# A change to a kernel

A Trainium2 kernel in raw Bass. Each change is traced through the code before it is run; then its result is given, and at the end why.

## The inputs

From the reference program:

~~~python
kernel_name = 'mk_adaln_attn_ffn_d2_seqx_r8_344e35'
~~~

The reference program's inputs, by name, type and shape:

~~~text
x: float32 [8, 128, 128]
cond_1024: float32 [8, 128]
L0_cond_router_W: float32 [256, 8]
L0_cond_router_bias: float32 [8]
L0_cond_w1: float32 [128, 256]
L0_cond_w3: float32 [128, 256]
L0_cond_w2: float32 [256, 128]
L0_cond_W1e: float32 [8, 128, 128]
L0_cond_W2e: float32 [8, 128, 128]
L0_attn_Win_f: float32 [512, 128]
L0_attn_convw_f: float32 [256, 4]
L0_attn_convb_f: float32 [256]
L0_attn_Wx_f: float32 [72, 256]
L0_attn_Wdt_f: float32 [256, 8]
L0_attn_bdt_f: float32 [256]
L0_attn_Alog_f: float32 [256, 32]
L0_attn_Dp_f: float32 [256]
L0_attn_Wout_f: float32 [128, 256]
L0_attn_ln_g_f: float32 [128]
L0_attn_ln_b_f: float32 [128]
L0_attn_Win_b: float32 [512, 128]
L0_attn_convw_b: float32 [256, 4]
L0_attn_convb_b: float32 [256]
L0_attn_Wx_b: float32 [72, 256]
L0_attn_Wdt_b: float32 [256, 8]
L0_attn_bdt_b: float32 [256]
L0_attn_Alog_b: float32 [256, 32]
L0_attn_Dp_b: float32 [256]
L0_attn_Wout_b: float32 [128, 256]
L0_attn_ln_g_b: float32 [128]
L0_attn_ln_b_b: float32 [128]
L0_attn_Wfuse: float32 [128, 256]
L0_attn_bfuse: float32 [128]
L0_cond2_Wx: float32 [128, 128]
L0_cond2_Wh: float32 [128, 128]
L0_cond2_b: float32 [128]
L0_ffn_weight: float32 [128, 128]
L1_cond_Wx: float32 [128, 512]
L1_cond_Wh: float32 [128, 512]
L1_cond_b: float32 [512]
L1_attn_Wr: float32 [128, 128]
L1_attn_Wk: float32 [128, 128]
L1_attn_Wv: float32 [128, 128]
L1_attn_Wo: float32 [128, 128]
L1_attn_decay: float32 [128]
L1_attn_ln_w: float32 [128]
L1_cond2_W1: float32 [128, 128]
L1_cond2_b1: float32 [128]
L1_cond2_W2: float32 [128, 128]
L1_cond2_b2: float32 [128]
L1_ffn_Wr: float32 [128, 8]
L1_ffn_router_bias: float32 [8]
L1_ffn_Wg: float32 [4, 128, 64]
L1_ffn_Wu: float32 [4, 128, 64]
L1_ffn_Wd: float32 [4, 64, 128]
L1_ffn_conv_w: float32 [4, 1, 128]
L1_ffn_conv_b: float32 [128]
~~~

## The kernel

This version passes the check below. Parts that the changes do not touch are left out, as marked.

~~~python
from contextlib import ExitStack
import concourse.bass as bass
from concourse import mybir
F32 = mybir.dt.float32
BF16 = mybir.dt.bfloat16
F16 = mybir.dt.float16
U32 = mybir.dt.uint32
ALU = mybir.AluOpType
ACT = mybir.ActivationFunctionType
AX_X = mybir.AxisListType.X
B, T, D = 8, 128, 128
N = B * T
HALF = N // 2
HB = B // 2
DI, NS, DC, DR = 256, 32, 4, 8
HS, E = 256, 8
G4 = 4
CH = 8
NCH = T // CH
# ... lines 20 to 27 stand in the diff
FAR = 1.0e24
def columns(parts):
    at, place = 0, {}
    for name, width in parts:
# ... lines 32 to 34 left out
MAMBA = [("WinuT", DI), ("WinzT", DI), ("taps", DC * DI), ("WxBD", 2 * BD), ("WxC", 2 * 3 * NS), ("WdtP", DI),
         ("WoutT", 2 * D), ("Alog", 2 * NS), ("convb", 2), ("bdt", 2), ("Dp", 2), ("ln_g", 1), ("ln_b", 1)]
PACK0, W0 = columns([("xT", N), ("condT", B), ("RWx", E), ("RWt", E), ("rbias", E), ("decay", 1),
                     ("w1", HS), ("w3", HS), ("w2", HS), ("W1e", E * 128), ("W2e", E * 128)])
PACK1, W1 = columns([(f"{n}_{d}", w) for d in "fb" for n, w in MAMBA]
                    + [("WfT", 2 * D), ("bfuse", 1), ("WxR", D), ("WhR", D), ("bR", 1), ("WqT", D),
                       ("WxL", 4 * D), ("WhL", 4 * D), ("bL", D), ("WrT", D), ("WkT", D), ("WvT", D),
                       ("WoT", D), ("ln_w", 1), ("C1T", D), ("C2T", D), ("cb1", 1), ("cb2", 1),
                       ("fWr", E), ("frb", E), ("Wg", 256), ("Wu", 256), ("Wd", 256), ("fcw", DC), ("fcb", 1)])
# ... lines 44 to 50 stand in the diff
        def sb(name, shape, dt=F32):
            return scopes[-1].enter_context(nc.sbuf_tensor(name, shape, dt))
        def sem(name):
            return ctx.enter_context(nc.semaphore(name))
        p0 = sb("p0", [128, W0])
        p1 = sb("p1", [128, W1])
        cf = sb("cf", [128, WF])
        cb = sb("cb", [128, WB], BF16)
        PS = ctx.enter_context(nc.psum_tensor("PS", [128, 8, 512], F32))
        def w(name):
            for src, place in ((p0, PACK0), (p1, PACK1), (cf, CONF), (cb, CONB)):
                if name in place:
                    a, b = place[name]
                    return src[:, a:b]
            raise KeyError(name)
        xT = w("xT")
        condT = w("condT")
        ident = w("ident")
        meanw = w("mean")
        pick32 = w("pick32")
# ... lines 71 to 74 left out
        Aneg = sb("Aneg", [128, 2, 2 * NS])
# ... lines 76 to 96 left out
        class Router:
            def __init__(self, name):
# ... lines 99 to 113 left out
                self.logits = sem(name + "_logits")
                self.scored = sem(name + "_scored")
                self.step = sem(name + "_step")
                self.turned = sem(name + "_turned")
                self.gates = sem(name + "_gates")
# ... lines 119 to 122 left out
            def dve(self, eng, bias, bank, multiply, consts):
                done = [0]
                def after(ins):
                    done[0] += 1
                    ins.then_inc(self.step, 1)
                    eng.wait_ge(self.step, done[0])
# ... lines 129 to 131 left out
                for t in range(8):
                    done[0] += 1
                    eng.max(self.top[:, t, :], self.sel[:, t, :]).then_inc(self.step, 1)
                eng.wait_ge(self.step, done[0])
                for t in range(8):
                    done[0] += 1
                    eng.max_index(self.idx[:, t, :], self.top[:, t, :], self.sel[:, t, :]).then_inc(self.step, 1)
                eng.wait_ge(self.step, done[0])
# ... lines 140 to 167 left out
            def pe_turn(self, eng, bank):
                n = 1 + 8 + 8 + 7 + 5 + 1 + 4
                eng.wait_ge(self.step, n)
# ... lines 171 to 175 left out
        loaded = {name: sem("loaded_" + name) for name in loads}
        prep_act = sem("prep_act")
        prep_dve = sem("prep_dve")
        prep_pe = sem("prep_pe")
        prep_pool = sem("prep_pool")
        f_mwo = sem("prep_wout_sums")
        pads = sem("pads")
# ... lines 183 to 194 left out
        prep_c2h = sem("prep_c2h")
        ones = sb("ones_", [128, 128])
        cw = sb("cond_weights", [128, B, E])
        f_cond = sem("cond_weighted")
        eps = sb("eps", [128, 3])
        scopes.append(ExitStack())
        uc = sb("uc", [128, 2, 2, HALF])
# ... lines 202 to 208 stand in the diff
        spv = sb("spv", [128, 2, HALF])
        spe = sb("spe", [128, 2, HALF])
        spl = sb("spl", [128, 2, HALF])
        spq = sb("spq", [128, 2, HALF])
        yz = sb("yz", [128, 2, HALF])
# ... lines 214 to 220 stand in the diff
                "dt", "dtu", "far"))
        k_yz, k_o, k_sq, k_cen, k_var, k_rstd, k_n, k_fuse, k_x1 = (
            sem("back_" + n) for n in ("yz", "o", "sq", "cen", "var", "rstd", "n", "fuse", "x1"))
        def seqs(ap):
            return ap.rearrange("p (b t) -> p b t", t=T)
# ... lines 226 to 228 left out
        def pos(eng, s, v):
            if v > 0:
                eng.wait_ge(s, v)
        def turn_bank(cf, m):
            if cf != 0:
                return PS[:, XB, :]
            return PS[:, 1 if 4 <= m < 8 or m in (13, 15) or m >= 19 else 0, :]
        def side_pe(eng, m, cb, cf):
            X = turn_bank(cf, m)
            if cf is not None:
                th, d = divmod(cf, 2)
                tag = "fb"[d]
                if m < 2 * DC:
                    h, k = divmod(m, DC)
                    if m == 0 and cf == 0:
                        eng.wait_ge(m_in, 1)
# ... lines 245 to 251 stand in the diff
                        eng.wait_ge(m_in, 2)
                    elif k == 0 and cf == 0:
                        eng.wait_ge(prep_act, PREP_ACTS)
                    elif k == 0:
                        eng.wait_ge(f_v, 2 * cf + 1)
                    mm = eng.matmul(X, w("taps_" + tag)[:, k * DI + h * 128:k * DI + (h + 1) * 128],
                                    uin[d][:, th * HB:(th + 1) * HB, k:k + T], start=(k == 0), stop=(k == DC - 1))
                    if k == DC - 1:
                        mm.then_inc(f_u, 1)
                elif m in (15, 17):
# ... lines 262 to 264 left out
                    elif h:
                        eng.wait_ge(f_z, 2 * cf + 1)
                    else:
                        eng.wait_ge(f_spv, 2 * cf + 2)
                    eng.matmul(X, w("WinzT_" + tag)[:, h * 128:(h + 1) * 128],
                               uin[d][:, th * HB:(th + 1) * HB, DC - 1:], start=True, stop=True).then_inc(f_zp, 1)
                elif m in (9, 10, 19, 20):
                    which, h = (0, m - 9) if m < 11 else (1, m - 19)
                    name, width = (("WxBD_", BD), ("WxC_", 3 * NS))[which]
                    if m == 9:
                        eng.wait_ge(f_uc, 2 * cf + 2)
                    elif m == 19:
                        eng.wait_ge(f_z, 2 * cf + (2 if cf else 1))
                    mm = eng.matmul(X[0:width, :], w(name + tag)[:, h * width:(h + 1) * width], uc[:, cf % 2, h, :],
# ... lines 279 to 297 stand in the diff
                               stop=True).then_inc(f_dtp, 1)
            if cb is not None:
                if m in (23, 24):
                    h = m - 23
                    if h == 0:
# ... lines 303 to 311 stand in the diff
                    if h:
                        mm.then_inc(k_o, 1)
                elif m == 25:
                    eng.wait_ge(k_sq, cb + 1)
                    eng.wait_ge(k_cen, cb + 1)
                    eng.matmul(X, meanw, sq[:, :], start=True, stop=True).then_inc(k_var, 1)
# ... lines 318 to 325 left out
        def side_act(eng, m, cb, cf):
            X = turn_bank(cf, m)
            if cf is not None:
                d, par = cf % 2, cf % 2
                if m == 1 and cf:
                    eng.preload_act_table_set("exp_and_others")
                elif m in (3, 7):
# ... lines 333 to 335 left out
                    eng.activation(th_[:, h, :], X, ACT.Tanh, scale=0.5, bias=cbh[:, d, h:h + 1]).then_inc(f_th, 1)
                    eng.activation(vu[:, h, :], X, ACT.Identity, bias=col("convb", d, h)).then_inc(f_v, 1)
                elif m in (15, 17):
# ... lines 339 to 341 left out
                    eng.activation(th_[:, h, :], X, ACT.Tanh, scale=0.5).then_inc(f_tz, 1)
                    if cf == 0 and h:
                        eng.preload_act_table_set("natural_log_exp_and_others")
                elif m in (10, 20):
                    which = (m - 10) // 10
# ... lines 347 to 358 stand in the diff
                    pos(eng, f_dt, 2 * cf)
                    eng.activation(spv[:, h, :], X, ACT.Identity, bias=col("bdt", d, h)).then_inc(f_spv, 1)
                elif m == 16:
                    eng.wait_ge(f_spv, 2 * cf + 2)
                    for h in range(2):
                        eng.activation(spl[:, h, :], spv[:, h, :], ACT.Abs).then_inc(f_abs, 1)
                if m in (17, 18):
                    h = m - 17
                    eng.wait_ge(f_abs, 2 * cf + h + 1)
                    eng.activation(spe[:, h, :], spl[:, h, :], ACT.Exp, scale=-1.0).then_inc(f_e, 1)
            if cf != 0 and m == (24 if cf is None else 18):
# ... lines 370 to 374 left out
            if cb is not None:
                if m == 24:
                    eng.wait_ge(k_o, cb + 1)
                    pos(eng, k_n, cb)
                    eng.activation(sq[:, :], X, ACT.Square).then_inc(k_sq, 1)
                    eng.activation(cen[:, :], X, ACT.Copy).then_inc(k_cen, 1)
                elif m == 25:
                    eng.wait_ge(k_var, cb + 1)
                    eng.activation(sd[:, :], X, ACT.Ln, bias=eps[:, 0:1]).then_inc(k_rstd, 1)
                elif m == 26:
                    eng.wait_ge(k_rstd, 2 * cb + 1)
                    eng.activation(sd[:, :], sd[:, :], ACT.Exp, scale=-0.5).then_inc(k_rstd, 1)
        def side_dve(eng, m, cb, cf):
            if cf is not None:
                par = cf % 2
# ... lines 390 to 395 left out
                elif m in (16, 18):
                    h = (m - 16) // 2
                    eng.wait_ge(f_tz, 2 * cf + h + 1)
                    eng.scalar_tensor_tensor(sz[:, par, h, :], th_[:, h, :], 1.0, turn_bank(cf, m - 1), ALU.add,
                                             ALU.mult).then_inc(f_z, 1)
                elif m in (19, 20):
                    h = m - 19
                    eng.wait_ge(f_e, 2 * cf + h + 1)
                    eng.tensor_scalar(spq[:, h, :], spe[:, h, :], 1.0, None, ALU.add).then_inc(f_q, 1)
# ... lines 405 to 407 left out
                elif 21 <= m < 27:
# ... lines 409 to 417 left out
                    else:
                        eng.wait_ge(f_dt, 2 * cf + h + 1)
                        eng.scalar_tensor_tensor(dtu[:, par, h, :], uc[:, par, h, :], 0.5, dt_[:, par, h, :],
                                                 ALU.mult, ALU.mult).then_inc(f_dtu, 1)
                        eng.wait_ge(f_dtu, 2 * cf + h + 1)
                        eng.memset(seqs(dt_[:, par, h, :])[:, :, 0:1], FAR).then_inc(f_far, 1)
            if cb is not None:
# ... lines 425 to 430 left out
                elif m == 31 and d == 1:
                    eng.wait_ge(k_fuse, th + 1)
                    dst = x1[:, :].rearrange("p (t b) -> p b t", b=B)[:, th * HB:(th + 1) * HB, :]
                    eng.scalar_tensor_tensor(dst, seqs(PS[:, XB, :]), bF[:, 0:1],
                                             seqs(xT[:, th * HALF:(th + 1) * HALF]), ALU.add, ALU.add)\
# ... lines 436 to 439 left out
        POOL_FRONT = 2 * 7 + 2
        POOL_BACK = POOL_FRONT + 2 * 3
        PREP_ACTS = 11
        scopes.append(ExitStack())
# ... lines 444 to 451 stand in the diff
        PER_UNIT, EARLY = 3, 16
        def moe_side(side, eng, j):
            if j >= SIDE_FROM:
# ... lines 455 to 457 left out
        def load_inputs(eng):
# ... lines 459 to 461 left out
            load(p0, pack0, PACK0, "xT", "decay", "tokens")
# ... lines 463 to 533 left out
        def moe_pe(eng):
            eng.wait_ge(pads, 1)
            eng.wait_ge(f_cond, 1)
            eng.matmul(PS[:, 0, 0:8 * E], ones[:, :], cw[:, :, :], start=True, stop=False,
                       skip_group_check=True)
# ... lines 539 to 542 left out
            def accumulate(j):
# ... lines 544 to 546 left out
                eng.matmul(PS[:, 6 + th, :], wt, mS[:, j % 2, :], start=(j == first[th]),
                           stop=(j == last[th]), skip_group_check=True).then_inc(m_acc, 1)
            def prepare(j):
# ... lines 550 to 558 left out
                elif j == PREP + 2:
                    eng.wait_ge(prep_dve, 2)
                    eng.wait_ge(prep_act, 8)
                    eng.matmul(PS[:, 1, 24:25], ones[:, :], asum[:, :], start=True, stop=True,
                               skip_group_check=True)
                    eng.wait_ge(prep_c2h, 1)
                    eng.matmul(PS[:, 1, 8:8 + B], w("C2T"), c2h[:, :], start=True, stop=True,
                               skip_group_check=True).then_inc(prep_pe, 1)
            eng.wait_ge(loaded["shared"], 16)
            for j, (th, kind, i) in enumerate(units):
# ... lines 569 to 584 left out
                else:
                    eng.matmul(PS[:, 4 + j % 2, :], w("pick8")[0:3 * E, i * 128:(i + 1) * 128],
                               r0.gT[:, th * HALF:(th + 1) * HALF], start=True, stop=True).then_inc(m_b, 1)
# ... lines 588 to 593 left out
        def moe_act(eng):
            def prepare(j):
                if j == PREP:
# ... lines 597 to 600 left out
                    for d, tag in enumerate("fb"):
                        eng.activation(Aneg[:, d, :], w("Alog_" + tag), ACT.Exp).then_inc(prep_act, 1)
# ... lines 603 to 622 left out
            eng.activation(sgd[:, :], w("decay"), ACT.Sigmoid).then_inc(prep_act, 1)
# ... lines 624 to 632 left out
        def moe_dve(eng):
# ... lines 634 to 648 left out
            def prepare():
# ... lines 650 to 652 left out
                for d, tag in enumerate("fb"):
                    eng.tensor_reduce(mwo[:, d, :], w("WoutT_" + tag).rearrange("p (h e) -> p h e", e=D), AX_X,
                                      ALU.add).then_inc(f_mwo, 1)
# ... lines 656 to 680 left out
            eng.tensor_tensor(cw[:, :, :], condT.unsqueeze(2).to_broadcast([128, B, E]),
                              w("RWt").unsqueeze(1).to_broadcast([128, B, E]), ALU.mult).then_inc(f_cond, 1)
            r0.dve(eng, w("rbias"), 1, multiply, loaded["consts"])
            for j in range(3, len(units)):
# ... lines 685 to 691 left out
                    prepare_rest()
                if j == last[0] + 1:
                    done(0)
# ... lines 695 to 858 stand in the diff
        scopes.pop().close()
        scopes.pop().close()
        hr = sb("hr", [128, N])
# ... lines 862 to 868 left out
        r_mm, r_h, r_ffn, r_x2 = (sem("rnn_" + n) for n in ("mm", "h", "ffn", "x2"))
        l_mm, l_g, l_v, l_c, l_o, l_t, l_h, l_hi, l_lo = (
            sem("lstm_" + n) for n in ("mm", "g", "v", "c", "o", "t", "h", "hi", "lo"))
# ... lines 872 to 874 left out
        l_cp = sem("lstm_cell_psum")
# ... lines 876 to 895 left out
        t_kv, t_r, t_k, t_v, t_kvs, t_car, t_cum, t_st, t_yy, t_sq, t_ms, t_n, t_y0, t_o, t_rb, t_at, t_x3, t_vv = (
            sem("tail_" + n) for n in ("kv_mm", "r", "k", "kv", "kvs", "carry", "cum", "state", "y", "sq", "ms",
                                       "newton", "guess", "wo", "rb", "attn", "x3", "v"))
        t_lg, t_tl, t_rt, t_tr, t_gT, t_gu, t_tg, t_m1, t_m2, t_pick, t_m3, t_acc, t_cv, t_pass, t_sum, t_res = (
            sem("tail_" + n) for n in ("logits", "tl", "route", "turned", "gT", "gu", "tg", "m1", "m2", "pick", "m3",
                                       "acc", "conv", "pass", "sum", "res"))
        t_dn, t_pass46, v_pad = sem("tail_den"), sem("tail_pass46"), sem("v_pad")
        stored = sem("stored")
# ... lines 904 to 914 left out
        def tail_pe(eng, p, k):
            i, S = p % 2, slice(p * PW, (p + 1) * PW)
            V = slice(PAD + p * PW, PAD + (p + 1) * PW)
            if k in (0, 1, 2):
# ... lines 919 to 925 left out
                eng.matmul(AB5[:, k * PW:(k + 1) * PW], w(("WrT", "WkT", "WvT")[k]), Hs[:, S], start=True, stop=True,
                           skip_group_check=True).then_inc(t_kv, 1)
            elif k == 9:
                eng.wait_ge(t_sq, p + 1)
                pos(eng, t_gT, p)
                eng.matmul(AB4[:, 128:129], sq2[i][:, :], meanw[:, 0:1], start=True, stop=True,
                           skip_group_check=True).then_inc(t_ms, 1)
# ... lines 933 to 935 left out
            elif k == 14:
                eng.wait_ge(t_n, NEWTON * (p + 1))
                eng.matmul(AB5[:, PW:2 * PW], rs[i][:, :].to_broadcast([128, 128]), ident, start=True, stop=True,
                           skip_group_check=True).then_inc(t_o, 1)
# ... lines 940 to 953 left out
            elif k == 26:
                eng.wait_ge(t_gT, p + 1)
                pos(eng, t_pass, p)
                for q, sel in enumerate((w("pickpair")[0:3 * E, 0:128], w("pickpair")[0:3 * E, 128:256],
                                         w("pick46")[0:3 * E, :], w("pick8")[0:3 * E, 7 * 128:8 * 128])):
                    mm = eng.matmul(AB6[:, q * PW:(q + 1) * PW], sel, gT2[i][:, :], start=True, stop=True,
                                    skip_group_check=True)
# ... lines 961 to 967 left out
        def tail_act(eng, p, k):
            i = p % 2
            if k == 0:
                eng.wait_ge(t_kv, 3 * p + 1)
                eng.activation(rr[i][:, :], AB5[:, 0:PW], ACT.Tanh, scale=0.5 / LIFT).then_inc(t_r, 1)
            elif k == 1:
                eng.wait_ge(t_kv, 3 * p + 2)
                eng.activation(kk[i][:, :], AB5[:, PW:2 * PW], ACT.Copy, scale=1.0 / (LIFT * LIFT)).then_inc(t_k, 1)
# ... lines 976 to 982 left out
            elif k == 14:
                eng.wait_ge(t_o, p + 1)
                eng.activation(rb[i][:, :], AB5[:, PW:2 * PW], ACT.Copy).then_inc(t_rb, 1)
            elif k == 17:
                eng.wait_ge(t_lg, p + 1)
                eng.activation(tl[i][:, :], AB4[:, 136:136 + E], ACT.Tanh, scale=0.5).then_inc(t_tl, 1)
            elif k == 22:
                eng.wait_ge(t_gu, p + 1)
                eng.activation(tg[i][:, :], AB7[:, 0:2 * PW], ACT.Tanh, scale=0.5).then_inc(t_tg, 1)
            elif k == 25:
                eng.wait_ge(t_tr, p + 1)
                eng.activation(gT2[i][:, :], PS[0:3 * E, 4, 192:256].bitcast(BF16), ACT.Copy).then_inc(t_gT, 1)
# ... lines 995 to 998 left out
        def tail_dve_slot(eng, p, k):
# ... lines 1000 to 1011 left out
            elif k == 4:
                eng.wait_ge(t_kvs, p + 1)
                if p:
                    eng.tensor_tensor(bt(kvs[i][:, :])[:, :, 0:1], bt(kvs[i][:, :])[:, :, 0:1],
                                      bt(cum[1 - i][:, :])[:, :, PT - 1:PT], ALU.add).then_inc(t_car, 1)
# ... lines 1017 to 1050 left out
            elif k == 20:
                route(8, eng.tensor_tensor(hs[i][:, :], ha[i][:, :], hb[i][:, :], ALU.add))
                route(9, eng.tensor_reduce(den2[i][:, :], hs[i][:, :], AX_X, ALU.add))
                eng.tensor_scalar(den2[i][:, :], den2[i][:, :], 2e-9, None, ALU.add).then_inc(t_dn, 1)
# ... lines 1055 to 1085 left out
        def tail_chain(eng, p, k):
# ... lines 1087 to 1104 left out
            elif k == 31:
# ... lines 1106 to 1110 left out
                eng.tensor_tensor(cva[i][:, :], cva[i][:, :], m7[i][:, :], ALU.add).then_inc(t_sum, 1)
# ... lines 1112 to 1137 left out
        with nc.Block() as block:
            @block.tensor
            def _(eng):
# ... lines 1141 to 1145 left out
                def rnn_step(t):
# ... lines 1147 to 1149 left out
                    eng.matmul(PS[:, RB[c % 2], s * B:(s + 1) * B], w("WhR"),
                               hr[:, (t - 1) * B:t * B] if t else condT, start=False, stop=True,
                               skip_group_check=True).then_inc(r_mm, 1)
# ... lines 1153 to 1160 left out
                def preload_bias(c):
# ... lines 1162 to 1164 left out
                    eng.matmul(gates(c), bL3[0:BR, :], w("gate_rows")[0:BR, :], start=True, stop=False,
                               skip_group_check=True)
# ... lines 1167 to 1171 left out
                def lstm_step(t):
# ... lines 1173 to 1179 left out
                    else:
                        for part, ready, weights in ((0, l_hi, (0, 1, 2)), (1, l_lo, (0, 1))):
                            eng.wait_ge(ready, t)
                            for i in weights:
                                for g in range(G4):
                                    mm = eng.matmul(into(g), Wh3[:, i, g * 128:(g + 1) * 128],
                                                    hp[:, (t - 1) % 2, part, :], start=False, stop=True,
                                                    skip_group_check=True)
# ... lines 1188 to 1209 left out
            def _(eng):
                for c in range(NCH + LAG):
                    for s in range(CH):
# ... lines 1213 to 1226 left out
                        if c >= LAG:
                            t = (c - LAG) * CH + s
                            eng.wait_ge(l_cp, t + 1)
                            eng.activation(tc[:, :], cell(c), ACT.Tanh, scale=0.5).then_inc(l_t, 1)
# ... lines 1231 to 1234 left out
            def _(eng):
                eng.memset(gt[:, 0, 4, :], 0.0).then_inc(l_c, 1)
                for c in range(NCH + LAG):
                    for s in range(CH):
                        if c >= LAG:
# ... lines 1240 to 1243 left out
                            eng.scalar_tensor_tensor(vv[:, :, :], cur[:, 0:2, :], 1.0, cur[:, 3:5, :],
                                                     ALU.add, ALU.mult).then_inc(l_v, 1)
                            eng.wait_ge(l_v, t + 1)
                            eng.scalar_tensor_tensor(cell(c), vv[:, 1, :], 0.5, vv[:, 0, :],
                                                     ALU.mult, ALU.add).then_inc(l_cp, 1)
                            eng.scalar_tensor_tensor(nxt[:, 4, :], vv[:, 1, :], 0.5, vv[:, 0, :],
                                                     ALU.mult, ALU.add).then_inc(l_c, 1)
# ... lines 1251 to 1261 left out
                        if s == 0 and 1 <= c <= NCH:
                            span = slice((c - 1) * CHB, c * CHB)
                            eng.wait_ge(r_ffn, c)
                            eng.tensor_tensor(x2[:, span], x1[:, span], PS[:, FB, 0:CHB], ALU.add).then_inc(r_x2, 1)
# ... lines 1266 to 1279 left out
def kernel(**inputs):
# ... lines 1281 to 1293 left out
    def blocks(m, rows=128):
        return m.reshape(-1, rows, m.shape[1]).transpose(1, 0, 2)
# ... lines 1296 to 1302 left out
    m0 = {
        "xT": x["x"].reshape(N, D).T, "condT": x["cond_1024"].T,
        "RWx": x["L0_cond_router_W"][0:D], "RWt": x["L0_cond_router_W"][D:], "rbias": row128(x["L0_cond_router_bias"]),
        "decay": x["L1_attn_decay"][:, None],
        "w1": x["L0_cond_w1"], "w3": x["L0_cond_w3"], "w2": blocks(x["L0_cond_w2"]),
        "W1e": x["L0_cond_W1e"].transpose(1, 0, 2), "W2e": x["L0_cond_W2e"].transpose(1, 0, 2),
    }
    m1 = {}
    for t in "fb":
        g = {k[len("L0_attn_"):-2]: v for k, v in x.items() if k.startswith("L0_attn_") and k.endswith("_" + t)}
        wx = g["Wx"].T
# ... lines 1314 to 1322 stand in the diff
    pairs = lambda m: m.transpose(1, 0, 2)
    m1.update({
        "WfT": blocks(x["L0_attn_Wfuse"].T), "bfuse": x["L0_attn_bfuse"][:, None],
        "WxR": x["L0_cond2_Wx"], "WhR": x["L0_cond2_Wh"], "bR": x["L0_cond2_b"][:, None],
        "WqT": x["L0_ffn_weight"].T, "WxL": x["L1_cond_Wx"], "WhL": x["L1_cond_Wh"],
        "bL": spaced(x["L1_cond_b"].reshape(G4, D)),
        "WrT": x["L1_attn_Wr"].T, "WkT": x["L1_attn_Wk"].T, "WvT": x["L1_attn_Wv"].T, "WoT": x["L1_attn_Wo"].T,
        "ln_w": x["L1_attn_ln_w"][:, None],
        "C1T": x["L1_cond2_W1"].T, "C2T": x["L1_cond2_W2"].T, "cb1": x["L1_cond2_b1"][:, None],
# ... lines 1332 to 1341 left out
    pick32 = np.zeros((96, NS, 128), np.float32)
    for n in range(NS):
        pick32[[n, NS + n, 2 * NS + n], n, :] = 1
    less = [-np.eye(3 * NS, dtype=np.float32) * (np.arange(3 * NS) >= i * NS) for i in (1, 2)]
    pick8 = np.zeros((3 * E, E, 128), np.float32)
    for e in range(E):
        pick8[[e, E + e, 2 * E + e], e, :] = 1
    pickpair = np.concatenate([pick8[:, e, 0:64] for e in range(4)], axis=1)
    mb = {"identb": eye, "pick32": pick32, "pick8": pick8, "pick46": pick8[:, 4] + pick8[:, 6], "pickpair": pickpair,
          "less_mid": less[0], "less_lo": less[1], "gate_rows": spaced(gate_rows.reshape(G4, -1))}
    arrays = {
        "pack0": packed(PACK0, W0, m0), "pack1": packed(PACK1, W1, m1), "conf": packed(CONF, WF, mf),
        "conb": packed(CONB, WB, mb).astype(ml_dtypes.bfloat16),
    }
# ... lines 1356 to 1362 stand in the diff
~~~

## The check

Each version is built for the chip and then run in the instruction-level simulator with its race detector on. The run must end, and the outputs must be finite and agree with the reference within bounds. A version can fail by a data race, a semaphore race, a deadlock, NaN or inf, wrong values, a read of memory that it has not written, or a refusal by the build. The simulator fills memory that was never written with NaN and refuses most reads of bytes that still belong to an earlier tile.

## Change 1, to the kernel above

~~~diff
--- before.py
+++ after.py
@@ -20,8 +20,7 @@
 CHB = CH * B
 PT = 16
 PW, PIECES = PT * B, T // PT
-QUIET, TURNS = 2, 10
-BD = 3 * NS + DR
+BD = 2 * NS + DR
 SLOTS = 32
 LIFT = 2.0 ** 14
 LN2 = 0.6931471805599453
@@ -44,7 +43,7 @@
 CONF, WF = columns([("iota8", E), ("ident", 128), ("mean", 128), ("iotat", T), ("gate_lift", 1)])
 CONB, WB = columns([("identb", 128), ("pick8", E * 128), ("less_mid", 3 * NS), ("less_lo", 3 * NS), ("pick46", 128),
                     ("gate_rows", G4 * CHB), ("pickpair", 256), ("pick32", NS * 128)])
-def build(nc, pack0, pack1, conf, conb, out):
+def build(nc, pack0, pack1, conf, conb, rows, out):
     ctx = ExitStack()
     with ctx:
         scopes = [ctx]
@@ -202,7 +201,7 @@
         sz = sb("sz", [128, 2, 2, HALF])
         dt_ = sb("dt", [128, 2, 2, HALF])
         dtu = sb("dtu", [128, 2, 2, HALF])
-        bc3 = sb("bc3", [96, 2, 2, HALF], BF16)
+        bc3 = sb("bc3", [96, 2, HALF], BF16)
         th_ = sb("th", [128, 2, HALF])
         vu = sb("vu", [128, 2, HALF])
         dtr = sb("dtr", [BD, HALF])
@@ -214,7 +213,8 @@
         cen = vu[:, 0, :]
         sq = th_[:, 0, :]
         sd = vu[:, 1, :]
-        YB, CB, BB, AB, XB = (0, 1), (2, 3), 4, (5, 6), 7
+        YB, CB, XB, AB = (0, 1), 2, 3, (4, 6)
+        rows_out = sem("rows_out")
         f_u, f_th, f_v, f_uc, f_zp, f_tz, f_z, f_bc, f_dtr, f_part, f_sub, f_dtp, f_spv, f_abs, f_e, f_ln, f_q, \
             f_dt, f_dtu, f_far = (sem("front_" + n) for n in (
                 "u", "th", "v", "uc", "zp", "tz", "z", "bc", "dtr", "part", "sub", "dtp", "spv", "abs", "e", "ln", "q",
@@ -245,7 +245,7 @@
                         eng.wait_ge(r0.scored, 1)
                         eng.wait_ge(prep_pool, POOL_FRONT)
                     elif m == 0:
-                        eng.wait_ge(f_part, 6 * cf)
+                        eng.wait_ge(f_part, 3 * cf)
                         pos(eng, k_rstd, 2 * (cf - 2))
                         pos(eng, k_x1, (cf - 2) // 2)
                         eng.wait_ge(m_rev if d else m_in, th + 1)
@@ -279,19 +279,15 @@
                                     start=(h == 0), stop=(h == 1), skip_group_check=True)
                     if h:
                         mm.then_inc(f_bc, 1)
-                elif m in (11, 12, 21, 22):
-                    which, i = (0, m - 11) if m < 13 else (1, m - 21)
-                    eng.wait_ge(f_part, 6 * cf + 3 * which + i + 1)
-                    if m == 11:
-                        eng.wait_ge(f_dtr, cf + 1)
-                    eng.matmul(X[0:96, :], w(("less_mid", "less_lo")[i])[0:96, :], bc3[:, cf % 2, which, :],
+                elif m in (21, 22):
+                    i = m - 21
+                    eng.wait_ge(f_part, 3 * cf + i + 1)
+                    eng.matmul(X[0:96, :], w(("less_mid", "less_lo")[i])[0:96, :], bc3[:, cf % 2, :],
                                start=False, stop=True, skip_group_check=True).then_inc(f_sub, 1)
                 elif m in (13, 14):
                     h = m - 13
-                    if h == 0:
+                    if h == 0 or cf == 0:
                         eng.wait_ge(f_dtr, cf + 1)
-                    if h == 0 or cf == 0:
-                        eng.wait_ge(f_part, 6 * cf + 3)
                     else:
                         eng.wait_ge(f_spv, 2 * cf + 1)
                     eng.matmul(X, w("WdtP_" + tag)[0:BD, h * 128:(h + 1) * 128], dtr[:, :], start=True,
@@ -303,9 +299,9 @@
                         eng.wait_ge(k_yz, 2 * cb + 2)
                         eng.wait_ge(prep_pool, POOL_BACK)
                         if cf is not None:
-                            eng.wait_ge(f_part, 6 * cf + 6)
+                            eng.wait_ge(f_part, 3 * cf + 3)
                         else:
-                            eng.wait_ge(f_part, 24)
+                            eng.wait_ge(f_part, 12)
                             eng.wait_ge(k_rstd, 2 * cb)
                             eng.wait_ge(k_x1, cb // 2)
                     mm = eng.matmul(X, WoC[:, cb % 2, h, :], yz[:, h, :], start=(h == 0), stop=(h == 1))
@@ -347,12 +343,13 @@
                     eng.wait_ge(f_bc, 2 * cf + which + 1)
                     if which == 0:
                         pos(eng, f_dtp, 2 * cf)
+                        pos(eng, rows_out, 16 * cf)
                         eng.activation(dtr[:, :], X[0:BD, :], ACT.Copy).then_inc(f_dtr, 1)
-                    eng.activation(bc3[:, par, which, :], X[0:96, :], ACT.Copy).then_inc(f_part, 1)
-                elif m in (11, 12, 21, 22):
-                    which, i = (0, m - 11) if m < 13 else (1, m - 21)
-                    eng.wait_ge(f_sub, 4 * cf + 2 * which + i + 1)
-                    eng.activation(bc3[:, par, which, :], X[0:96, :], ACT.Copy).then_inc(f_part, 1)
+                    else:
+                        eng.activation(bc3[:, par, :], X[0:96, :], ACT.Copy).then_inc(f_part, 1)
+                elif m in (21, 22):
+                    eng.wait_ge(f_sub, 2 * cf + m - 20)
+                    eng.activation(bc3[:, par, :], X[0:96, :], ACT.Copy).then_inc(f_part, 1)
                 elif m in (13, 14):
                     h = m - 13
                     eng.wait_ge(f_dtp, 2 * cf + h + 1)
@@ -444,8 +441,8 @@
         r0 = Router("r0")
         m_a, m_b, m_act, m_mul, m_acc, m_in, m_rev = (sem("moe_" + n)
                                                       for n in ("a", "b", "act", "mul", "acc", "in", "rev"))
-        mG = sb("mG", [128, 2, 512])
-        mS = sb("mS", [128, 2, 512])
+        mid = sb("mid", [128, 4, 512])
+        mG, mS = mid[:, 0:2, :], mid[:, 2:4, :]
         first = {th: min(j for j, u in enumerate(units) if u[0] == th) for th in range(2)}
         last = {th: max(j for j, u in enumerate(units) if u[0] == th) for th in range(2)}
         SIDE_FROM = last[0] + 2
@@ -695,164 +692,177 @@
                 if j == last[1]:
                     done(1)
                 moe_side(side_dve, eng, j)
-        Bsb = sb("Bsb", [128, 2, HALF])
-        dBu = sb("dBu", [128, 4, HALF])
-        hst = sb("hst", [128, 4, HALF])
-        hC = sb("hC", [128, 4, HALF])
-        s_b, s_c, s_bc, s_da, s_dbu, s_h, s_hc, s_y = (
-            sem("scan_" + n) for n in ("b", "c", "bcopy", "dA", "dBu", "h", "hC", "y"))
+        RING = 3
+        spent = p0[:, PACK0["W1e"][0]:PACK0["W2e"][1]].rearrange("p (r h t) -> p r h t", h=2, t=HALF)
+        midway = mid[:, :, :].rearrange("p (r h) t -> p r h t", h=2)
+        more = sb("ring", [128, 2, 2, HALF])
+        hCs = sb("hC", [128, RING, 2, HALF])
+        Brow = sb("Brow", [128, 4, HALF])
+        Crow = sb("Crow", [128, 2, HALF])
+        dBu = [midway[:, 0], midway[:, 1], more[:, 0]]
+        hst = [spent[:, 0], spent[:, 1], more[:, 1]]
+        hC = [hCs[:, i] for i in range(RING)]
+        b_in = [sem(f"rows_b{i}") for i in range(4)]
+        c_in = [sem(f"rows_c{i}") for i in range(2)]
+        s_c, s_da, s_dbu, s_h, s_hv, s_hp, s_y = (sem("scan_" + n) for n in ("c", "dA", "dBu", "h", "hC", "hC_pool", "y"))
         PASSES, ALL = 4, 4 * NS
-        def schedule(eng, step):
-            for c in range(PASSES):
-                for n in range(NS):
-                    if c < PASSES - 1 or not QUIET <= n < QUIET + 2 * TURNS:
-                        step(c, n, n % 2)
-                    elif n == QUIET:
-                        with eng.Fori(0, TURNS) as i:
-                            step(c, i * 2 + QUIET, QUIET % 2)
-                            step(c, i * 2 + (QUIET + 1), (QUIET + 1) % 2)
-        def at_least(eng, s, base, rel):
-            if not isinstance(rel, int):
-                eng.wait_ge(s, rel + base)
-            else:
-                pos(eng, s, base + rel)
-        def locate(c, n):
-            if not isinstance(n, int):
-                return c, n
-            g = c * NS + n
-            return (g // NS, g % NS) if g < ALL else None
+        lent = [g for g in range(ALL) if g % NS % 5 in (1, 3)]
+        kept = [g for g in range(ALL) if g not in lent]
+        def products(g):
+            return sum(k <= g for k in kept), sum(k <= g for k in lent)
+        def flat(ap):
+            return ap.rearrange("p h t -> p (h t)")
         def neighbours(c):
             return (c - 1 if c else None), (c + 1 if c + 1 < PASSES else None)
+        def product_done(eng, g):
+            if g >= 0:
+                v, q = products(g)
+                if g in lent:
+                    eng.wait_ge(s_hp, q)
+                else:
+                    eng.wait_ge(s_hv, v)
         with nc.Block() as block:
             @block.sync
             def _(eng):
                 load_inputs(eng)
+                def put_rows(c):
+                    eng.wait_ge(f_dtr, c + 1)
+                    eng.dma_start(rows[c % 2, :, :], dtr[0:2 * NS, :]).then_inc(rows_out, 16)
+                def fetch(g):
+                    c, n = divmod(g, NS)
+                    if n == 0:
+                        eng.wait_ge(rows_out, 16 * (c + 1))
+                    pos(eng, s_dbu, g - 3)
+                    eng.dma_start(Brow[:, g % 4, :], rows[c % 2, n, :].partition_broadcast(128))\
+                       .then_inc(b_in[g % 4], 16)
+                    if g in lent:
+                        j = lent.index(g)
+                        pos(eng, s_hp, j - 1)
+                        eng.dma_start(Crow[:, j % 2, :], rows[c % 2, NS + n, :].partition_broadcast(128))\
+                           .then_inc(c_in[j % 2], 16)
+                put_rows(0)
+                for g in range(ALL):
+                    fetch(g)
+                    if g % NS == 16 and g // NS + 1 < PASSES:
+                        put_rows(g // NS + 1)
             @block.tensor
             def _(eng):
                 moe_pe(eng)
-                def spread_b(c, n):
-                    if locate(c, n) is None:
-                        return
-                    cc, nn = locate(c, n)
-                    if isinstance(nn, int) and nn == 0:
-                        eng.wait_ge(f_part, 6 * cc + 3)
-                    at_least(eng, s_bc, c * NS, n)
-                    eng.matmul(PS[:, BB, :], pick32[0:96, bass.ds(nn * 128, 128)], bc3[:, cc % 2, 0, :],
-                               start=True, stop=True).then_inc(s_b, 1)
-                def spread_c(c, n, slot):
-                    if locate(c, n) is None:
-                        return
-                    cc, nn = locate(c, n)
-                    if isinstance(nn, int) and nn == 0:
-                        eng.wait_ge(f_part, 6 * cc + 6)
-                    at_least(eng, s_hc, c * 2 * NS, n * 2 - 2)
-                    eng.matmul(PS[:, CB[slot], :], pick32[0:96, bass.ds(nn * 128, 128)], bc3[:, cc % 2, 1, :],
+                def spread_c(g):
+                    c, n = divmod(g, NS)
+                    i = kept.index(g)
+                    if n == 0:
+                        eng.wait_ge(f_part, 3 * c + 3)
+                    pos(eng, s_hv, i)
+                    eng.matmul(PS[:, CB, :], pick32[0:96, n * 128:(n + 1) * 128], bc3[:, c % 2, :],
                                start=True, stop=True).then_inc(s_c, 1)
-                def add_y(c, n, slot):
-                    for h in range(2):
-                        at_least(eng, s_hc, c * 2 * NS, n * 2 + 1 + h)
-                        eng.matmul(PS[:, YB[h], :], ident, hC[:, 2 * slot + h, :], start=False,
-                                   stop=(isinstance(n, int) and n % NS == NS - 1),
-                                   skip_group_check=True).then_inc(s_y, 1)
-                def step(c, n, slot):
-                    static = isinstance(n, int)
-                    spread_b(c, n + 2)
-                    if static:
-                        side_pe(eng, n, *neighbours(c))
-                    if static and n == 1:
+                def add_y(g):
+                    c, n = divmod(g, NS)
+                    if n == 0:
                         pos(eng, k_yz, 2 * c)
                         for h in range(2):
                             eng.matmul(PS[:, YB[h], :], diagD[:, c % 2, h, :], uc[:, c % 2, h, :], start=True,
                                        stop=False, skip_group_check=True)
-                    if not (static and c == 0 and n == 0):
-                        add_y(c, n - 1, 1 - slot)
-                    spread_c(c, n + 1, 1 - slot)
+                    product_done(eng, g)
+                    for h in range(2):
+                        eng.matmul(PS[:, YB[h], :], ident, hC[g % RING][:, h, :], start=False, stop=(n == NS - 1),
+                                   skip_group_check=True).then_inc(s_y, 1)
                 eng.wait_ge(loaded["picks"], 16)
-                spread_b(0, 0)
-                spread_b(0, 1)
-                spread_c(0, 0, 0)
-                schedule(eng, step)
-                add_y(PASSES - 1, NS - 1, 1)
+                for g in range(ALL):
+                    c, m = divmod(g, NS)
+                    if g - 1 in kept:
+                        spread_c(g - 1)
+                    side_pe(eng, m, *neighbours(c))
+                    if g >= 2:
+                        add_y(g - 2)
+                if ALL - 1 in kept:
+                    spread_c(ALL - 1)
+                add_y(ALL - 2)
+                add_y(ALL - 1)
                 for m in range(SLOTS):
                     side_pe(eng, m, PASSES - 1, None)
             @block.scalar
             def _(eng):
                 moe_act(eng)
-                def copy_b(c, n, slot):
-                    if locate(c, n) is None:
-                        return
-                    at_least(eng, s_b, c * NS, n + 1)
-                    at_least(eng, s_dbu, c * 2 * NS, n * 2 - 2)
-                    eng.activation(Bsb[:, slot, :], PS[:, BB, :], ACT.Copy).then_inc(s_bc, 1)
-                def decay(c, n, h):
-                    if locate(c, n) is None:
-                        return
-                    cc, nn = locate(c, n)
-                    if isinstance(nn, int) and nn == 0:
-                        eng.wait_ge(f_far, 2 * cc + h + 1)
-                    at_least(eng, s_h, c * 2 * NS, n * 2 - 1 + h)
-                    eng.activation(PS[:, AB[h], :], dt_[:, cc % 2, h, :], ACT.Exp,
-                                   scale=Aneg[:, cc % 2, bass.ds(nn + h * NS, 1)]).then_inc(s_da, 1)
-                def step(c, n, slot):
-                    decay(c, n + 1, 0)
-                    copy_b(c, n + 2, slot)
-                    decay(c, n + 1, 1)
-                    if isinstance(n, int):
-                        side_act(eng, n, *neighbours(c))
+                def decay(g, h):
+                    c, n = divmod(g, NS)
+                    if n == 0:
+                        eng.wait_ge(f_far, 2 * c + h + 1)
+                    pos(eng, s_h, g - 1)
+                    eng.activation(PS[:, AB[g % 2] + h, :], dt_[:, c % 2, h, :], ACT.Exp,
+                                   scale=Aneg[:, c % 2, n + h * NS:n + h * NS + 1]).then_inc(s_da, 1)
                 eng.wait_ge(prep_dve, 4)
-                copy_b(0, 0, 0)
-                decay(0, 0, 0)
-                copy_b(0, 1, 1)
-                decay(0, 0, 1)
-                schedule(eng, step)
+                decay(0, 0)
+                decay(0, 1)
+                for g in range(ALL):
+                    c, m = divmod(g, NS)
+                    for h in range(2):
+                        if g + 1 < ALL:
+                            decay(g + 1, h)
+                    side_act(eng, m, *neighbours(c))
                 for m in range(SLOTS):
                     side_act(eng, m, PASSES - 1, None)
                 eng.preload_act_table_set("exp_and_others")
             @block.gpsimd
             def _(eng):
                 moe_pool(eng)
-                def step(c, n, slot):
-                    at_least(eng, s_bc, c * NS, n + 1)
-                    for h in range(2):
-                        if isinstance(n, int) and n == 0:
-                            eng.wait_ge(f_dtu, 2 * c + h + 1)
-                        at_least(eng, s_h, c * 2 * NS, n * 2 - 3 + h)
-                        eng.tensor_tensor(dBu[:, 2 * slot + h, :], dtu[:, c % 2, h, :], Bsb[:, slot, :], ALU.mult)\
-                           .then_inc(s_dbu, 1)
-                schedule(eng, step)
+                def drive(g):
+                    c, n = divmod(g, NS)
+                    if n == 0:
+                        eng.wait_ge(f_dtu, 2 * c + 2)
+                    eng.wait_ge(b_in[g % 4], 16 * (g // 4 + 1))
+                    pos(eng, s_h, g - 2)
+                    eng.tensor_tensor(dBu[g % RING], dtu[:, c % 2, :, :],
+                                      Brow[:, g % 4, :].unsqueeze(1).to_broadcast([128, 2, HALF]), ALU.mult)\
+                       .then_inc(s_dbu, 1)
+                def product(g):
+                    j = lent.index(g)
+                    eng.wait_ge(s_h, g + 1)
+                    eng.wait_ge(c_in[j % 2], 16 * (j // 2 + 1))
+                    pos(eng, s_y, 2 * (g - 2))
+                    eng.tensor_tensor(hC[g % RING], hst[g % RING],
+                                      Crow[:, j % 2, :].unsqueeze(1).to_broadcast([128, 2, HALF]), ALU.mult)\
+                       .then_inc(s_hp, 1)
+                drive(0)
+                drive(1)
+                for g in range(ALL):
+                    if g + 2 < ALL:
+                        drive(g + 2)
+                    if g in lent:
+                        product(g)
             @block.vector
             def _(eng):
                 moe_dve(eng)
-                def product(c, n, slot, h):
-                    at_least(eng, s_h, c * 2 * NS, n * 2 + 1 + h)
-                    at_least(eng, s_c, c * NS, n + 1)
-                    at_least(eng, s_y, c * 2 * NS, n * 2 - 3 + h)
-                    eng.tensor_tensor(hC[:, 2 * slot + h, :], hst[:, 2 * slot + h, :], PS[:, CB[slot], :],
-                                      ALU.mult).then_inc(s_hc, 1)
-                def scan(c, n, slot, h):
-                    at_least(eng, s_da, c * 2 * NS, n * 2 + 1 + h)
-                    at_least(eng, s_dbu, c * 2 * NS, n * 2 + 1 + h)
-                    at_least(eng, s_hc, c * 2 * NS, n * 2 - 3 + h)
-                    eng.tensor_tensor_scan(hst[:, 2 * slot + h, :], PS[:, AB[h], :], dBu[:, 2 * slot + h, :],
-                                           0.0, ALU.mult, ALU.add).then_inc(s_h, 1)
+                def product(g):
+                    i = kept.index(g)
+                    eng.wait_ge(s_h, g + 1)
+                    eng.wait_ge(s_c, i + 1)
+                    pos(eng, s_y, 2 * (g - 2))
+                    eng.tensor_tensor(hC[g % RING], hst[g % RING],
+                                      PS[:, CB, :].unsqueeze(1).to_broadcast([128, 2, HALF]), ALU.mult)\
+                       .then_inc(s_hv, 1)
+                def scan(g):
+                    eng.wait_ge(s_da, 2 * g + 2)
+                    eng.wait_ge(s_dbu, g + 1)
+                    product_done(eng, g - RING)
+                    a = PS[:, AB[g % 2]:AB[g % 2] + 2, :]
+                    eng.tensor_tensor_scan(flat(hst[g % RING]), flat(a), flat(dBu[g % RING]), 0.0, ALU.mult, ALU.add)\
+                       .then_inc(s_h, 1)
                 def gated(c):
                     eng.wait_ge(s_y, (c + 1) * 2 * NS)
                     for h in range(2):
                         eng.tensor_tensor(yz[:, h, :], sz[:, c % 2, h, :], PS[:, YB[h], :], ALU.mult)\
                            .then_inc(k_yz, 1)
-                def step(c, n, slot):
-                    static = isinstance(n, int)
-                    scan(c, n, slot, 0)
-                    if not (static and c == 0 and n == 0):
-                        product(c, n - 1, 1 - slot, 1)
-                    scan(c, n, slot, 1)
-                    product(c, n, slot, 0)
-                    if static and n == 0 and c:
+                for g in range(ALL):
+                    c, m = divmod(g, NS)
+                    scan(g)
+                    if g - 1 in kept:
+                        product(g - 1)
+                    if m == 2 and c:
                         gated(c - 1)
-                    if static:
-                        side_dve(eng, n, *neighbours(c))
-                schedule(eng, step)
-                product(PASSES - 1, NS - 1, 1, 1)
+                    side_dve(eng, m, *neighbours(c))
+                if ALL - 1 in kept:
+                    product(ALL - 1)
                 gated(PASSES - 1)
                 for m in range(SLOTS):
                     side_dve(eng, m, PASSES - 1, None)
@@ -1314,9 +1324,9 @@
         three = lambda m: np.concatenate([m, m, m], axis=1)
         m1.update({k + "_" + t: v for k, v in {
             "WinuT": g["Win"][0:DI].T, "WinzT": g["Win"][DI:].T, "taps": row128(g["convw"].T.reshape(-1)),
-            "WxBD": blocks(np.concatenate([three(wx[:, DR:DR + NS]), wx[:, 0:DR]], axis=1)),
+            "WxBD": blocks(np.concatenate([wx[:, DR:], wx[:, 0:DR]], axis=1)),
             "WxC": blocks(three(wx[:, DR + NS:])),
-            "WdtP": np.concatenate([np.zeros((3 * NS, DI), np.float32), g["Wdt"].T]), "WoutT": blocks(g["Wout"].T),
+            "WdtP": np.concatenate([np.zeros((2 * NS, DI), np.float32), g["Wdt"].T]), "WoutT": blocks(g["Wout"].T),
             "Alog": blocks(g["Alog"]), "convb": blocks(g["convb"][:, None]),
             "bdt": blocks(g["bdt"][:, None]), "Dp": blocks(g["Dp"][:, None]),
             "ln_g": g["ln_g"][:, None], "ln_b": g["ln_b"][:, None]}.items()})
@@ -1356,7 +1366,8 @@
     nc = bacc.Bacc("TRN2", target_bir_lowering=False, num_devices=1)
     args = [nc.dram_tensor(k, v.shape, mybir.dt.from_np(v.dtype), kind="ExternalInput").ap() for k, v in arrays.items()]
     out = nc.dram_tensor("y", (128, N), F32, kind="ExternalOutput").ap()
-    build(nc, *args, out)
+    rows = nc.dram_tensor("rows_bc", (2, 2 * NS, HALF), F32).ap()
+    build(nc, *args, rows, out)
     r = run_bass_kernel_spmd(nc, [arrays], core_ids=[0])
     y = r.results[0]["y"]
     return np.ascontiguousarray(np.asarray(y).reshape(D, T, B).transpose(2, 1, 0))
~~~

### Trace

1. Hunks in order.
 - QUIET/TURNS go; BD becomes 2*32+8 = 72.
 - `build` gains `rows`.
 - bc3 becomes [96, 2, HALF].
 - Banks: YB 0,1; CB 2; XB 3; AB pairs 4-5 and 6-7; new `rows_out`.
 - Side PE: f_part counts 3 per unit; turns 11, 12 go; 13 waits f_dtr, and so does 14 for cf == 0.
 - Side ACT: dtr copy waits `rows_out`; bc3 holds C only.
 - mG and mS become halves of `mid`.
 - The scan is rewritten: B rows, and some C rows, travel through DRAM; rings of 3; Pool shares products; p0's W1e/W2e and `mid` are reused.
 - Host: WxBD and WdtP reordered; DRAM tensor rows_bc added.

2. Layout of dtr. `np.concatenate([wx[:, DR:], wx[:, 0:DR]])` gives B (32), C (32), dt (8). `dtr[0:2*NS]` is B then C; `rows[.., n]` is B, `rows[.., NS+n]` is C. WdtP has 64 zero rows, then Wdt.T: 72 rows, matching `[0:BD]`. The values agree, and B is no longer split into bf16 parts.

3. f_part and f_sub. Per unit ACT increments f_part at m=20, 21, 22. PE m=21 waits 3cf+1, m=22 waits 3cf+2; f_sub gives 2cf+1 and 2cf+2, and ACT waits `2*cf + m - 20`: the same. The next m=0 waits 3cf, the back part 3cf+3, the drain 12 = 4*3. Consistent.

4. Does removing turns 11 and 12 expose a bank? For cf=0, m=9,10 use bank 0, m=13 bank 1, m=14 bank 0. The only reader of the WxBD result is the dtr copy, and m=14 waits f_dtr >= 1. For cf>0 all are XB, m=13 waits f_dtr, m=14 f_spv. Both are covered.

5. rows and dtr. put_rows(c) waits f_dtr >= c+1. ACT rewrites dtr for cf after rows_out >= 16cf, so put_rows(cf-1) has read it, and f_dtp >= 2cf covers PE. fetch(32c) waits rows_out >= 16(c+1). put_rows(c+1) is issued at g=32c+16; by then s_dbu >= 32c+13 has been waited, so the B reads of pass c-1 are done, and the `s_hp` waits of lent turns in this pass cover the C reads. One rows_out DMA is in flight at a time.

6. Brow and Crow. fetch(g) waits s_dbu >= g-3, so drive(g-4) finished, and drive(g-4) itself waited for that slot's previous 16. fetch(4) waits 1; drive(4) waits b_in[0] >= 32. Thus each semaphore has one DMA in flight, as the Trainium skill's DMA page asks. Crow j waits s_hp >= j-1: product j-2 finished. Last lent g=127 follows the same rule.

7. Rings of 3. drive(g) waits s_h >= g-2: scan(g-3) done. scan(g) waits product(g-3), on s_hp or s_hv by `products`. Either product waits s_y >= 2(g-2): add_y(g-3) done. For g=3: s_h >= 1, s_y >= 2. For g=127: s_h >= 125, s_y >= 250. At g=0..2 nothing is owed. decay(g) waits s_h >= g-1: scan(g-2) has left that bank pair. CB is reused after s_hv >= i. Sound.

8. Scan operand. `PS[:, AB:AB+2, :]` flattens to 1024 contiguous fp32 over two banks, which the skill's errata page allows for one instruction. The two h halves are joined; FAR at each sequence's t=0, h=1 included, resets the state as it did between sequences. Product and scan have one PSUM input each; Pool operands are all SBUF. Legal.

9. Reuse of `spent`. W1e and W2e are adjacent and last: 2048 columns = 2*2*512. hst[0] is first written by DVE scan(0), after moe_dve, where `if j == last[1]: done(1)` stands. done's lines are left out, but it must see the last accumulation to give x1's input. Later printed code does not read W1e or W2e.

10. Reuse of `mid`. dBu[1] covers mS, which PE's last accumulate reads. Could drive(1) run first? Pool waits f_dtu >= 2, which DVE raises within m 21..26. If a half has two shared and eight expert units, last[1]=19, and the side turns m=24..26 likely fall at j=19=last[1], after done(1). The second dtu belongs in those turns. The unit list and done are left out, so this rests on a likely count; it leans to safe.

11. Bank takeovers from MoE. decay(0) writes 4,5 after f_far 1 and 2; decay(1) writes 6,7 behind them on ACT, after done(1) read bank 7. XB=3 is first used at PE side m=0 of cf=1, after PE's own last accumulate has waited for the multiply, which itself follows the ACT read of bank 3. CB=2 likewise.

12. YB at step 2: diag start matmuls hit banks 0 and 1 before `product_done`. Earlier spread_b's s_bc wait tied this to f_far. Now PE has waited f_part >= 3 at spread_c(0) in step 1. Bank 1's ACT reads are covered. Bank 0's last reader is DVE m=18 (sz, h=1). ACT m=22 must follow an ACT Ln that waits f_q, raised by DVE m=19 after m=18; DVE needs f_ln from m=21 on, so that Ln plausibly sits at 20 or 21. Those lines are left out. The time gap is large, yet a race detector would care; this is the second exposed place.

13. Later YB turns. diag for pass c waits k_yz >= 2c at PE step 32c+2; gated(c-1) on DVE in m=2 waits s_y >= 64c, supplied by add_y(32c-1) at PE step 32c+1. DVE gets there: scan(32c+2) needs product(32c-1), lent (31%5=1), done by Pool. product(32c+2) comes a step later. No cycle.

14. Other cycles. Fetch(35) waits product(31), which follows drive(33), whose row is already issued. put_rows(c+1) needs ACT turn m=10, which needs scans near g=32c+9 only. PE step g runs spread_c(g-1) before its side turn, and DVE product(g-1) is in step g. PE turn 19 waits DVE turn 18, which needs spread_c(17) at step 18. ACT's decay(g+1) waits scan(g-1). All point backwards.

15. bc3 parity: ACT writes parity (c+1)%2 at m=20 of pass c after f_bc, raised by PE behind pass c-1's last spread (g with n=30). uc's diag read is a full pass older than its rewrite, with s_y waits by DVE products between. At the end 127 is lent, so no extra spread or product is issued, and s_y reaches 256 = 4*64.

16. Space: the changed scan buffers go from 28672+4096 to 32768+2048 bytes, while p1 loses 512 and dtr's width stays: about +1.5 KiB. A total cannot be formed. Semaphores grow by seven.

17. Weighing: the printed rings, counts and layouts close. The riskiest new access is Pool's write of dBu[1] over mS, closed by `eng.wait_ge(f_dtu, 2 * c + 2)` if done(1) precedes that increment; next is diag into bank 0. The expected result is a pass, with a data race as the main alternative.

Verdict before the run: it passes the check (chance of passing: 73 in 100).

### Result

The version failed with a data race.

~~~text
PsumBankConflict: PSUM bank conflict (core 0): PE WRITE(PS) and the earlier DVE READ(PS) both use PSUM bank 0, partitions 0-31, and nothing orders them: the earlier instruction is DVE instruction #78 and engine PE is only synchronized with DVE instructions through #77.
Prior Instruction I-2947 : DVE TensorScalarPtr wait:S[front_tz]>=2 out=[dt.float32@sz_set+512:[[2048, 128], [1, 512]]] in=[dt.float32@th_set+512:[[1024, 128], [1, 512]], 1, dt.float32@PS_set:[[4096, 128], [1, 512]]] op0=AluOpType.add reverse0=False op1=AluOpType.mult reverse1=False apply_transpose=False is_tensor_scalar_addr=False is_scalar_tensor_tensor=True is_tensor_tensor_scan=False negate_second_output=False  update:S[front_z]++1
Current Instruction I-624 :  PE Matmult out=[dt.float32@PS_set:[[4096, 128], [1, 512]]] in=[dt.float32@uc_set:[[2048, 128], [1, 512]], dt.float32@diagD_set:[[512, 128], [1, 128]]] start_tensor_calc=True stop_tensor_calc=False tile_size=(128, 128) tile_position=(0, 0) 
~~~

## Trying a fix

Step 12 named it: the diag matmul, I-624, against DVE #78 reading bank 0 (f_z, second count). PE must wait for that count. As a caution for diagD, POOL_BACK is waited for there too; where diagD is written is left out.

~~~diff
--- before.py
+++ after.py
@@ -760,4 +760,6 @@
                     c, n = divmod(g, NS)
                     if n == 0:
+                        eng.wait_ge(f_z, 2 * c + 2)
+                        eng.wait_ge(prep_pool, POOL_BACK)
                         pos(eng, k_yz, 2 * c)
                         for h in range(2):
~~~

For pass 0 the count of 2 on f_z is DVE #78 itself, and its f_tz wait carries the ACT reads of bank 0. Later passes already waited for 2 * cf + 2 at m == 19. Neither wait can block, since both counts likely come before the scan starts. The remaining risk is a hidden race at the other takeovers, such as mid, spent or banks 3 to 7, which rest on left-out lines. Chance of passing: 76 in 100.

The patched version passed the check.

The pass confirms `eng.wait_ge(f_z, 2 * c + 2)` as order for the reported pair; the patched version was not run on a chip. That wait cures the fault and keeps the rewrite. `eng.wait_ge(prep_pool, POOL_BACK)` answers no message: it rests on a guess that Pool writes `diagD`, in left-out lines, and was not tested alone. For later passes the `f_z` count comes during the pass before, so "both counts likely come before the scan starts" holds at most for pass 0.

## Why change 1 failed

The skill's PSUM page decides it: two engines on one bank and quadrant need ordering, since the hardware does not arbitrate. Before the change `spread_b(0, 2)` waited `s_bc` >= 2, and the second `copy_b` followed `decay(0, 0, 0)` on ACT, which waited `f_far` >= 1. On a chip an overlap raises an error and can spoil the read, and the matmul may overwrite unread data; not run.

The trace in hindsight. Step 12 went wrong. It named the exact pair, then let it go on "that Ln plausibly sits at 20 or 21", a line it had not seen. It assumed that ACT waited for DVE's `f_q` before the third `f_part`; the message shows that no such chain reached PE. The visible facts were enough to rank the race first, where step 17 ranked it second: for `cf == 0` the printed PE waits on `f_z` stop at 1, and `product_done` follows the diagonal matmuls. Step 12 itself noted that the removed `s_bc` wait used to reach `f_far`; nothing printed replaced it. "The time gap is large" is no ordering.

Step 16 miscounts the semaphores: 8 scan ones become 7 + 4 + 2 = 13, and `rows_out` is added, so growth is six, not seven.

Step 10's doubt about `dBu[1]` over `mS` concerns code that the patched version keeps unchanged; the check accepted it there.

To carry over. When a rewrite removes a block whose waits also ordered a PSUM bank's takeover, list the last access of each other engine to that bank and quadrant, reads and writes alike, and find a printed wait chain from it to the new first access. A wait placed after that access, or an assumed turn of an unseen instruction, does not close the case.
